# A change to a kernel

A Trainium2 kernel in raw Bass. Each change is traced through the code before it is run; then its result is given, and at the end why.

## The inputs

From the reference program:

~~~python
kernel_name = 'mk_gnn_ffn_d1_gnn_r8_f9ee32'
~~~

The reference program's inputs, by name, type and shape:

~~~text
x: float32 [6250, 256]
src: int32 [200000]
dst: int32 [200000]
edge_type_16: int32 [200000]
L0_gnn_relvectors: float32 [16, 256]
L0_gnn_w_ih: float32 [768, 256]
L0_gnn_w_hh: float32 [768, 256]
L0_gnn_b_ih: float32 [768]
L0_gnn_b_hh: float32 [768]
L0_ffn_Wg: float32 [256, 8]
L0_ffn_bg: float32 [8]
L0_ffn_W1: float32 [8, 256, 512]
L0_ffn_b1: float32 [8, 512]
L0_ffn_W2: float32 [8, 512, 256]
L0_ffn_b2: float32 [8, 256]
~~~

## The kernel

This version passes the check below. Parts that the changes do not touch are left out, as marked.

~~~python
from contextlib import ExitStack
from math import ceil, floor, sqrt
import numpy as np
import concourse.bass as bass
from concourse import mybir
F32 = mybir.dt.float32
BF16 = mybir.dt.bfloat16
F16 = mybir.dt.float16
F32R = mybir.dt.float32r
I32 = mybir.dt.int32
I16 = mybir.dt.int16
U8 = mybir.dt.uint8
# ... lines 13 to 17 left out
N, D, E, R = 6250, 256, 200000, 16
# ... lines 19 to 22 left out
UP = 2048.0
DOWN = 1.0 / UP
BIG = 1.0e6
CH = 128
GC = 4
GE = GC * CH
GROUPS = 392
RT = -(-GROUPS // 128)
# ... lines 31 to 33 left out
PARTS = 3
PD = 2 * D
HEAD = 210
NS = (GROUPS - HEAD) // STEP_G
# ... lines 38 to 42 left out
HI = 49
HIS = HI + 1
ZONES = [(0, 32, 4, 4, 32), (32, 60, 2, 4, 28), (60, 100, 2, 6, 20), (100, 150, 1, 5, 25), (150, 192, 1, 6, 21),
         (192, HEAD, 1, 7, 18)]
WIDTHS = sorted({z[3] for z in ZONES})
AWX = WIDTHS[-1]
GMAX = max(z[4] for z in ZONES)
IOTA = HI * AWX
MERGE = 256
BUFS = 10
SUB = 125
T = 2 * SUB
TILES = N // T
LN_ROWS = 48
# ... lines 57 to 62 stand in the diff
SPACE = 6
PIECES = 3
SLACK = 2000
BOUNDARY = int(N * (GE * HEAD / E) ** 2) // T
LIVE = 3 * T
LAPS = (N - 1) // LIVE
BANDS = 5
BT = TILES // BANDS
TB = 256
RS = 6528
BLOCKS = (2 * N + NE * (TB - 1)) // TB
XR = 6
PADS = TB
# ... lines 76 to 83 left out
    out, at = [], 0
# ... lines 85 to 102 left out
assert HEAD % 2 == 0
# ... lines 104 to 106 left out
def plan():
# ... lines 108 to 118 left out
    for t in range(TILES):
        at = 0
        if t >= BOUNDARY:
            row = GROUPS if t == TILES - 1 else min(GROUPS, ceil(sum(edges_to(t + 1)) / GE))
            at = max(at, row - HEAD + 1)
# ... lines 124 to 142 left out
def band_runs():
    bands = []
    for b in range(BANDS):
        runs = []
# ... lines 147 to 152 left out
    most = max(sum(w for _, _, w in runs) for runs in bands)
    for runs in bands:
        runs[-1][2] += most - sum(w for _, _, w in runs)
# ... lines 156 to 159 left out
    at = 0
# ... lines 161 to 165 left out
def groups_of(h):
    return [g for g in range(len(GROUPED)) if HALF_OF[g] == h]
def bursts_of(h):
    out = []
    for g in groups_of(h):
# ... lines 171 to 175 left out
def stage_of(h, offset):
    return [i for i in range(TILES) if BEGIN[i] + offset == h]
def limits():
    lo, hi = np.zeros(RT * 128), np.full(RT * 128, 4.0 * N)
    for row in range(HEAD, GROUPS):
        read = [t for t, h in zip(ORDER, READ) if h < row - HEAD + 2 and t >= BOUNDARY]
# ... lines 182 to 192 left out
def shape_constants():
# ... lines 194 to 200 left out
    tail = row >= HEAD
# ... lines 202 to 219 left out
def gnn_ffn_kernel(nc, x, src, dst, etype, rel, w_ih, w_hh, b_ih, b_hh, Wg, bg, W1, b1, W2, b2,
                   c_ident, c_ramp, c_cols, c_half, out):
    h_dram = nc.dram_tensor("h_table", [N, PD], F16).ap()
# ... lines 223 to 226 left out
    with ExitStack() as ctx:
        def sb(name, shape, dt=F32):
            return ctx.enter_context(nc.sbuf_tensor(name, shape, dt))
        def sem(name):
            return ctx.enter_context(nc.semaphore(name))
# ... lines 232 to 242 left out
        rels = sb("rels", [R, PARTS, D], BF16)
        wg = sb("wg", [128, KT, NE])
        wg3 = sb("wg3", [128, KT, PARTS, NE], BF16)
# ... lines 246 to 262 left out
        src_t = sb("src_t", [128, GROUPS * GC], I16)
        dst_t = sb("dst_t", [128, GROUPS * GC], I16)
        typ_t = sb("typ_t", [128, GROUPS * GC], U8)
        base_i = sb("base_i", [1, GROUPS - HEAD], I32)
# ... lines 267 to 274 left out
        st = sb("st", [128, LN_J, 6])
        mv = sb("mv", [128, 2, LN_J, 2])
        var = sb("var", [128, 2, LN_J])
        std = sb("std", [128, 2, LN_J])
        rstd = sb("rstd", [128, 2, LN_J])
        nmr = sb("nmr", [128, 2, LN_J])
# ... lines 281 to 285 left out
        with ExitStack() as third:
# ... lines 287 to 289 left out
            late("w_gap", [128, (HI * PD + 2 * HIS * 128 - NE * 4 * WCH) // 2])
# ... lines 291 to 308 left out
        with ExitStack() as first:
            def early(name, shape, dt=F32):
                return first.enter_context(nc.sbuf_tensor(name, shape, dt))
            early("h_place", [128, HI * PD], F16)
# ... lines 313 to 317 left out
            early("xc_gap", [128, (HI * PD + 2 * HIS * 128 + RING_G * GC * PD) // 2 - HI * PD // 2 - 3 * RT * GE - GE - 12 * D - 256])
            xc = early("xc", [128, XB, LN_J, D])
# ... lines 320 to 327 left out
        hs = sb("hs", [128, HI, PD], F16)
        amat = sb("amat", [128, 2, HIS, 128], F16)
        ring = sb("ring", [128, RING_G, GC, PD], F16)
        h_in = sb("h_in", [SUB, 2, PD], F16)
# ... lines 332 to 358 left out
        slo_i = sb("slo_i", [128, HEAD * GC], I16)
        slo = sb("slo", [128, HEAD * GC])
        comb = sb("comb", [128, HEAD * GC])
        acc = sb("acc", [128, KT, ACOLS])
        with ExitStack() as early:
            to_slots = early.enter_context(nc.sbuf_tensor("to_slots", [GMAX, len(WIDTHS), 128], F32))
        s_h = sb("s_h", [128, D], F32R)
        s_l = sb("s_l", [128, D], F32R)
        mergem = sb("mergem", [128, MERGE], F32R)
        wih_h = sb("wih_h", [128, KT, 3 * D], F32R)
        wih_l = sb("wih_l", [128, KT, 3 * D], F32R)
        whh_h = sb("whh_h", [128, KT, 3 * D], F32R)
        whh_l = sb("whh_l", [128, KT, 3 * D], F32R)
        pads = c_cols[:, NCOL + NROWC:].rearrange("p (j q) -> p j q", j=2)
        nat_i = nat[:, :, :, :].bitcast(I32)
# ... lines 374 to 380 stand in the diff
            a_ready a_used a_windows a_group a_moved a_cons a_high a_low a_merged a_added s_groups s_slots
            g_idx g_type g_onehot g_counts g_cts g_agg g_half g_added g_ramp
            h_loaded x_loaded x_stored h_trans hT_ready h_l_ready red_ready hn_done hn_ready r_done r_ready rhn_ready
            z_done z_ready in_done pre_n n_ready gru_ready gru_trans x1_ready var_ready std_ready x2n_ready x2_trans
            x2h_ready x2l_ready scores_done mask_ready ranks_done slots_ready
# ... lines 386 to 394 stand in the diff
         a_ready, a_used, a_windows, a_group, a_moved, a_cons, a_high, a_low, a_merged, a_added, s_groups, s_slots,
         g_idx, g_type, g_onehot, g_counts, g_cts, g_agg, g_half, g_added, g_ramp,
         h_loaded, x_loaded, x_stored, h_trans, hT_ready, h_l_ready, red_ready, hn_done, hn_ready, r_done, r_ready, rhn_ready,
         z_done, z_ready, in_done, pre_n, n_ready, gru_ready, gru_trans, x1_ready, var_ready, std_ready, x2n_ready, x2_trans,
         x2h_ready, x2l_ready, scores_done, mask_ready, ranks_done, slots_ready,
# ... lines 400 to 406 stand in the diff
        gathered = [sem(f"gathered{r}") for r in range(RING_G)]
        scattered = [sem(f"scattered{n}") for n in range(2)]
        x_in = [sem(f"x_in{n}") for n in range(XR)]
        y_added = [sem(f"y_added{n}") for n in range(2)]
        def table_whole(eng):
            for c in range(LN_CH + 1):
                eng.wait_ge(s_hst[c], 16)
        def chunk_rows(c):
            return (128, LN_J) if c < LN_CH else (LN_REST, 1)
        def paths(eng, fast, general):
            eng.wait_ge(s_flag, 1)
            bad = eng.value_load(flag[0:1, 0:1], min_val=0, max_val=4 * RT * GC * 128)
            with eng.If(bad < 1):
# ... lines 420 to 435 left out
        def _(sp):
            def load_chunk(c):
                if c < LN_CH:
                    rows = x[c * LN_J * 128:(c + 1) * LN_J * 128, :].rearrange("(j p) d -> p j d", p=128)
                    sp.dma_start(xc[:, c % XB, :, :], rows).then_inc(s_xc[c % XB], 16)
                else:
                    sp.dma_start(xc[0:LN_REST, c % XB, 0, :], x[128 * LN_ROWS:N, :]).then_inc(s_xc[c % XB], 16)
            load_chunk(0)
            load_chunk(1)
            sp.dma_start(to_slots[:, :, :], c_ramp[0:GMAX, WIN + R:].rearrange("p (w s) -> p w s", s=128)).then_inc(s_const, 16)
            for to, a in ((ident, c_ident), (ramp, c_ramp[:, 0:WIN + R]), (iota, c_half[:, 0:IOTA]), (cols, c_cols[:, 0:NCOL])):
                sp.dma_start(to[:, :], a).then_inc(s_const, 16)
# ... lines 448 to 450 left out
            for n, a in enumerate((dst, src, etype)):
                sp.dma_start(nat_i[:, n, 0:rows, :],
                             a[0:rows * 128 * GE].rearrange("(r p e) -> p r e", p=128, e=GE)).then_inc(s_nat[n], 16)
                if n == 0:
                    sp.wait_ge(s_pads, 1)
# ... lines 456 to 459 left out
                sp.dma_start(nat_i[whole:whole + 1, n, rows, 0:left],
                             a[at:at + left].rearrange("(p e) -> p e", p=1)).then_inc(s_nat[n], 16)
                if n < 2:
                    load_chunk(n + 2)
            for n, w in enumerate((w_ih, w_hh)):
                sp.dma_start(wnat[:, n, :, :], w.rearrange("(m p) d -> p m d", p=128)).then_inc(s_wnat, 16)
            sp.dma_start(bias_rows[0:32, :], b1.rearrange("e (s p) -> (e s) p", p=128)).then_inc(s_wnat, 16)
            sp.dma_start(bias_rows[32:38, :], b_ih.rearrange("(m p) -> m p", p=128)).then_inc(s_wnat, 16)
            sp.dma_start(bias_rows[38:44, :], b_hh.rearrange("(m p) -> m p", p=128)).then_inc(s_wnat, 16)
            sp.dma_start(rel_raw, rel).then_inc(s_rel, 16)
            sp.dma_start(wg[:, :, :], Wg.rearrange("(k p) e -> p k e", p=128)).then_inc(s_weights, 16)
            for j in range(2):
                sp.dma_start(bgb[:, j * NE:(j + 1) * NE], bg.rearrange("(a e) -> a e", a=1).to_broadcast([128, NE])).then_inc(s_weights, 16)
# ... lines 473 to 479 stand in the diff
                    rows_ = h_dram[c * LN_J * 128:(c + 1) * LN_J * 128, :].rearrange("(j p) q -> p j q", p=128)
                    sp.dma_start(rows_, hs[:, c * LN_J:(c + 1) * LN_J, :]).then_inc(s_hst[c], 16)
                else:
                    sp.dma_start(h_dram[128 * LN_ROWS:N, :], hs[0:LN_REST, HI - 1, :]).then_inc(s_hst[c], 16)
            sp.wait_ge(s_base, 1)
            sp.dma_start(base_dram.rearrange("(r p c) -> p r c", r=RT, p=128), place[:, :, :]).then_inc(s_based, 16)
            sp.wait_ge(s_based, 16)
            for first, end, k, aw, size, c in zone_batches():
                zone = base_dram[GC * first:GC * end].rearrange("(c g k) -> g c k", g=size, k=k)
                sp.dma_start(group_i[0:size, c].unsqueeze(2), zone[:, :, 0:1], allow_slow_non_contiguous=True).then_inc(s_groups, 16)
            tail = base_dram.rearrange("(n k) -> n k", k=GC)[HEAD:GROUPS, 0:1]
            sp.dma_start(base_i[0:1, :], tail.rearrange("n k -> k n"), allow_slow_non_contiguous=True).then_inc(s_groups, 16)
            table_whole(sp)
# ... lines 493 to 548 left out
                sp.dma_start(xrows[:, b % XR, :, :], xs_dram[ds(at, TB), :].rearrange("(j p) q -> p j q", p=128)).then_inc(x_in[b % XR], 16)
                if b == 1:
                    sp.dma_start(b2bc[:, :, :].rearrange("p e d -> p (e d)"),
                                 b2.rearrange("e d -> (e d)").rearrange("(a n) -> a n", a=1).to_broadcast([128, NE * D])).then_inc(late_loaded, 16)
            for n in range(2):
                sp.wait_ge(y_added[n], 32 * ((BLOCKS + 1 - n) // 2))
            flat_out = out.rearrange("n d -> (n d)").rearrange("(a m) -> a m", m=1000)
            flat_rows = out_dram[0:N, :].rearrange("n d -> (n d)").rearrange("(a m) -> a m", m=1000)
            sp.dma_start(flat_out, flat_rows).then_inc(out_written, 16)
            sp.wait_ge(out_written, 16)
        @block.gpsimd
        def _(pool):
            nc.gpsimd.memset(acc[:, :, :], 0.0).then_inc(s_zero, 1)
            nc.gpsimd.memset(ones[:, :], 1.0).then_inc(s_ones, 1)
# ... lines 563 to 568 stand in the diff
            def gather(r, slot, g):
                for j in range(GC):
                    nc.gpsimd.indirect_dma_start(
                        out=ring[:, r, j, :], out_offset=None, in_=h_dram,
                        in_offset=bass.IndirectOffsetOnAxis(ap=idx[:, slot, g * GC + j:g * GC + j + 1], axis=0),
                    ).then_inc(gathered[r], 16)
            def scatter(i):
                pool.wait_ge(slots_ready, i + 1)
                for c in range(2):
                    for j in range(2):
                        nc.gpsimd.indirect_dma_start(
                            out=xs_dram, out_offset=bass.IndirectOffsetOnAxis(ap=slots[:, i % 2, c * 2 + j:c * 2 + j + 1], axis=0),
                            in_=xrow[:, i % 2, j, :], in_offset=None).then_inc(scattered[i % 2], 16)
# ... lines 582 to 621 left out
        def _(act):
            def out_table(q):
# ... lines 624 to 626 left out
                o = (src_t, typ_t)[n][:, r * 128 * GC:(r * 128 + g) * GC].rearrange("p (g j) -> p g j", j=GC)
                nc.scalar.activation(o, P[2 + q % 4][:, :].rearrange("p (j g) -> p g j", j=GC)[:, 0:g, :], ACT.Copy).then_inc(s_tr_out, 1)
            def out_weights(q):
                act.wait_ge(s_tr, 3 * RT + q + 1)
                w, m = (wih_h, whh_h)[q // 3], q % 3
                nc.scalar.activation(w[:, :, m * 256:(m + 1) * 256],
                                     P[(6, 7, 2, 3, 4, 5)[q]][:, :].rearrange("p (k m) -> p k m", k=KT), ACT.Copy).then_inc(s_tr_out, 1)
            def roots(c):
                np_, nj = chunk_rows(c)
                act.wait_ge(s_ln_var, c + 1)
                nc.scalar.activation(std[0:np_, c % 2, 0:nj], var[0:np_, c % 2, 0:nj], ACT.Sqrt, scale=DOWN * DOWN).then_inc(s_ln_std, 1)
            roots(0)
            for c in range(LN_CH + 1):
                np_, nj = chunk_rows(c)
                act.wait_ge(s_ln_coef, c + 1)
                for j in range(nj):
                    ins = nc.scalar.activation(xc[0:np_, c % XB, j, :], xc[0:np_, c % XB, j, :], ACT.Identity,
                                               bias=nmr[0:np_, c % 2, j:j + 1], scale=rstd[0:np_, c % 2, j:j + 1])
                ins.then_inc(s_ln_h, 1)
                if c < LN_CH:
                    roots(c + 1)
                act.wait_ge(s_ln_h, c + 1)
                if c == LN_CH:
                    act.wait_ge(s_head, 1)
                nc.scalar.activation(hs[0:np_, c * LN_J:c * LN_J + nj, 0:D], xc[0:np_, c % XB, 0:nj, :], ACT.Copy).then_inc(s_part1, 1)
# ... lines 652 to 659 left out
            def move_group(g):
                b = BATCH_OF[g]
                first, size, aw = BATCHED[b]
                at = g - first
                act.wait_ge(a_group, g + 1)
                if at == 0 and b >= 2:
                    act.wait_ge(a_cons, b - 1)
                s = size - 1 - at
                nc.scalar.activation(amat[:, b % 2, :, s * aw:(s + 1) * aw],
                                     P[2 + g % 2][:, 0:HIS * aw].rearrange("p (h w) -> p h w", w=aw), ACT.Copy).then_inc(a_moved, 1)
# ... lines 670 to 715 left out
            def fast():
                act.wait_ge(s_small, 1)
                move_counts(0)
                for h in range(ENDS):
                    n, s = divmod(h, 2)
                    for i in stage_of(h, 2):
                        bias_hn(i)
                    for i in stage_of(h, 7):
                        root(i)
                    if h + 4 in ADDED_AT:
                        high_sums(ADDED_AT.index(h + 4))
                    bursts = bursts_of(h)
                    for g in bursts[0] if bursts else []:
                        move_group(g)
                    for i in stage_of(h, 0):
                        copy_hT(i)
                    for i in stage_of(h, 2):
                        gate_r(i)
                        if 1 <= i <= WJOBS:
                            high_weights(i - 1)
# ... lines 736 to 745 stand in the diff
                act.wait_ge(s_small, 1)
                for b in range(BANDS):
                    with act.Fori(0, STEPS * BW) as v:
                        act.wait_ge(g_counts, v + (b * (STEPS * BW) + 1))
                        nc.scalar.activation(cts[:, :], P[0][0:R, 256:256 + STEP_G * WIN], ACT.Copy).then_inc(g_cts, 1)
                    for i in range(b * BT, b * BT + BT):
                        copy_hT(i)
                        bias_hn(i)
                        gate_r(i)
                        if 1 <= i <= WJOBS:
                            high_weights(i - 1)
                        gate_n(i)
                        gate_z(i)
# ... lines 759 to 788 left out
        def _(dve):
            count = [0]
            def link(ins):
                count[0] += 1
                ins.then_inc(dve_chain, 1)
                dve.wait_ge(dve_chain, count[0])
            nc.vector.memset(zero[:, :], 0.0)
            nc.vector.memset(nat[:, 1:3, RT - 1, :], 0.0)
            nc.vector.memset(nat_i[:, 0, RT - 1, :], -1).then_inc(s_pads, 1)
            nc.vector.memset(hs[96:128, HI - 1, :], 0.0).then_inc(s_head, 1)
            def statistics(c):
                np_, nj = chunk_rows(c)
                b = c % 2
                dve.wait_ge(s_xc[c % XB], 16 * (c // XB + 1))
                for j in range(nj):
                    ins = nc.vector.bn_stats(st[0:np_, j, :], xc[0:np_, c % XB, j, :])
# ... lines 805 to 808 left out
                nc.vector.tensor_scalar_add(var[0:np_, b, 0:nj], mv[0:np_, b, 0:nj, 1], EPS).then_inc(s_ln_var, 1)
            def coefficients(c):
                np_, nj = chunk_rows(c)
                b = c % 2
                dve.wait_ge(s_ln_std, c + 1)
                if c >= 2:
                    dve.wait_ge(s_ln_h, c - 1)
                link(nc.vector.reciprocal(rstd[0:np_, b, 0:nj], std[0:np_, b, 0:nj]))
                nc.vector.scalar_tensor_tensor(nmr[0:np_, b, 0:nj], mv[0:np_, b, 0:nj, 0], -1.0, rstd[0:np_, b, 0:nj],
                                               ALU.mult, ALU.mult).then_inc(s_ln_coef, 1)
                dve.wait_ge(s_ln_coef, c + 1)
            def rest(c):
                np_, nj = chunk_rows(c)
                dve.wait_ge(s_part1, c + 1)
                at = hs[0:np_, c * LN_J:c * LN_J + nj, :]
                nc.vector.tensor_tensor(at[:, :, D:PD], xc[0:np_, c % XB, 0:nj, :], at[:, :, 0:D], ALU.subtract).then_inc(s_rest1, 1)
# ... lines 825 to 833 left out
            def first_targets():
                link(nc.vector.tensor_scalar(tmin[:, :], nat[:, 0, RT - 1, :], 0.0, BIG, ALU.is_lt, ALU.mult))
# ... lines 836 to 838 left out
            def bases():
                dve.wait_ge(s_const, 16 * 5)
# ... lines 841 to 843 left out
                link(nc.vector.tensor_tensor(max2[:, :, :], max2[:, :, :], is_two.unsqueeze(2).to_broadcast([128, RT, 2]), ALU.mult))
                link(nc.vector.tensor_tensor(max4[:, :], max4[:, :], is_four, ALU.mult))
# ... lines 846 to 848 left out
                link(nc.vector.tensor_tensor(base4[:, :, :], base4[:, :, :], each(w_less), ALU.subtract))
# ... lines 850 to 858 left out
                link(nc.vector.tensor_tensor(lap[:, :, :], lap[:, :, :], each(lap_row), ALU.mult))
                link(nc.vector.tensor_tensor(lap[:, :, :], base4[:, :, :], lap[:, :, :], ALU.subtract))
                link(nc.vector.tensor_tensor(place[:, :, :], lap[:, :, :], each(off_row), ALU.add))
                nc.vector.tensor_copy(ident16[:, :], ident[:, :]).then_inc(s_base, 1)
                dve.wait_ge(s_violb, 1)
                link(nc.vector.tensor_scalar(ok[:, :], P[0][:, 0:1], 0.5, None, ALU.is_lt))
                nc.vector.tensor_copy(flag[:, :], P[0][0:1, 0:1])
                link(nc.vector.tensor_scalar(base_, base_, ok[:, 0:1], None, ALU.mult))
                nc.vector.tensor_tensor(chunks, chunks, base_.unsqueeze(2).to_broadcast([128, RT * GC, CH]), ALU.subtract).then_inc(s_natd, 1)
            def targets():
                for r in range(RT):
                    g = min(128, GROUPS - r * 128)
                    dve.wait_ge(s_tr, 2 * RT + r + 1)
# ... lines 872 to 883 stand in the diff
                link(nc.vector.tensor_copy(wg3[:, :, 1, :], wg_rest[:, :, :]))
                link(nc.vector.tensor_tensor(wg3[:, :, 2, :], wg_rest[:, :, :], wg3[:, :, 1, :], ALU.subtract))
                nc.vector.tensor_scalar(bgb[:, :], bgb[:, :], UP, None, ALU.mult)
                nc.vector.memset(ones3[:, :], 1.0)
                nc.vector.tensor_copy(carry[:, :], rowc[:, 0:NE])
                dve.wait_ge(s_tr_out, 2 * RT + 6)
                for q in range(6):
                    (low_w, high_w), m = ((wih_l, wih_h), (whh_l, whh_h))[q // 3], q % 3
                    nc.vector.tensor_tensor(low_w[:, :, m * 256:(m + 1) * 256],
                                            P[(6, 7, 2, 3, 4, 5)[q]][:, :].rearrange("p (k m) -> p k m", k=KT),
                                            high_w[:, :, m * 256:(m + 1) * 256], ALU.subtract)
                dve.wait_ge(s_bias, 1)
                link(nc.vector.tensor_copy(bias[:, :], P[1][:, 0:44]))
                link(nc.vector.tensor_tensor(half_rz[:, :], bihc[:, 0:4], bhhc[:, 0:4], ALU.add))
                nc.vector.tensor_scalar(half_rz[:, :], half_rz[:, :], 0.5, None, ALU.mult).then_inc(s_small, 1)
                dve.wait_ge(s_zero, 1)
                dve.wait_ge(s_groups, 16 * (len(ZONES) + 1))
            statistics(0)
            statistics(1)
            coefficients(0)
            statistics(2)
# ... lines 905 to 916 stand in the diff
            rest(3)
# ... lines 918 to 926 stand in the diff
            nc.vector.memset(ok[:, :], 0.0).then_inc(s_flag, 1)
            def lay_indices(n):
                col = (HEAD + STEP_G * n) * GC
                nc.vector.tensor_copy(idx[:, n % IDXR, :], src_t[:, col:col + SC]).then_inc(idx_ready, 1)
            def build(n):
                col = (HEAD + STEP_G * n) * GC
                nc.vector.tensor_tensor(onehot[:, n % 2, :, :],
                                        dst_t[:, col:col + SC].unsqueeze(2).to_broadcast([128, SC, WIN]),
                                        ramp[:, 0:WIN].unsqueeze(1).to_broadcast([128, SC, WIN]), ALU.is_equal)
                nc.vector.tensor_tensor(onetype[:, n % 2, :, :],
                                        typ_t[:, col:col + SC].unsqueeze(2).to_broadcast([128, SC, R]),
                                        ramp[:, WIN:WIN + R].unsqueeze(1).to_broadcast([128, SC, R]), ALU.is_equal).then_inc(onehots, 1)
            places = {}
            def find_places(n):
                for g in range(STEP_G):
                    m = STEP_G * n + g
                    places[m] = dve.value_load(base_i[0:1, m:m + 1], min_val=RING0, max_val=RING0 + LIVE - 1)
            def add_sums(n):
                for g in range(STEP_G):
                    m = STEP_G * n + g
                    dve.wait_ge(agg_done, STEP_G * (n + 1))
                    if m:
                        dve.wait_ge(acc_added, m)
                    w = acc[:, :, ds(places[m], WIN)]
# ... lines 951 to 960 stand in the diff
                for first, end, k, aw, size, c in zone_batches():
                    r = slice(GC * first, GC * end)
                    ins = nc.vector.scalar_tensor_tensor(comb[:, r], comb[:, r], aw / 128.0, dst_t[:, r], ALU.mult, ALU.add)
                link(ins)
            def head_slots():
                dve.wait_ge(s_slots, 1)
                link(nc.vector.tensor_tensor(slot_at[:, :], P[4][:, 0:BATCHES], slot_less, ALU.add))
            def head_windows(pair, aw):
                col = SC * (HEAD // 2 - 1 - pair)
                if pair >= 2:
                    last = max(g for g in range(len(GROUPED)) if HEAD // 2 - 1 - GROUPED[g][0] // 2 <= pair - 2)
                    dve.wait_ge(a_group, last + 1)
                nc.vector.tensor_tensor(wone[:, pair % 2, :, 0:aw],
# ... lines 974 to 978 left out
            def head_build(g):
                row, c, k, aw = GROUPED[g]
                pair = HEAD // 2 - 1 - row // 2
# ... lines 982 to 984 left out
                for n in range(k):
# ... lines 986 to 988 left out
                    nc.vector.tensor_scalar(lone[:, (seq + n) % BUFS, :], iota[:, 0:128], slo[:, col:col + 1], None, ALU.is_equal)
                    nc.vector.tensor_scalar(cone[:, (seq + n) % BUFS, 0:HI * aw], iota[:, 0:HI * aw], comb[:, col:col + 1], None, ALU.is_equal).then_inc(a_ready, 1)
            def low_sums(b):
# ... lines 992 to 996 left out
                link(nc.vector.tensor_tensor(s_l[0:used, :], P[1 + 3 * (b % 2)][0:used, 0:D], s_h[0:used, :], ALU.subtract))
                nc.vector.tensor_tensor(s_l[0:used, :], P[1 + 3 * (b % 2)][0:used, D:PD], s_l[0:used, :], ALU.add).then_inc(a_low, 1)
            def head_add(b):
# ... lines 1000 to 1002 left out
                begun = sum(h <= ADDED_AT[b] for h in READ)
# ... lines 1004 to 1008 left out
            def take_sums(i, at, clear):
# ... lines 1010 to 1013 left out
                link(nc.vector.tensor_scalar(red_h[:, :, :], sums, DOWN, None, ALU.mult))
                nc.vector.scalar_tensor_tensor(red_l[:, :, :], sums, DOWN, red_h[:, :, :], ALU.mult, ALU.subtract).then_inc(red_ready, 1)
# ... lines 1016 to 1018 left out
            def fast_sums(i):
# ... lines 1020 to 1023 left out
                if t <= BOUNDARY:
                    dve.wait_ge(a_added, sum(at < h for at in ADDED_AT))
# ... lines 1026 to 1034 left out
            def low_h(i):
                dve.wait_ge(hT_ready, i + 1)
                nc.vector.scalar_tensor_tensor(h_l[:, :, :].rearrange("p k t -> p (k t)"), P[6][:, 0:KT * T], DOWN,
                                               h_h[:, :, :].rearrange("p k t -> p (k t)"), ALU.mult, ALU.subtract).then_inc(h_l_ready, 1)
            def add_rhn(i):
                dve.wait_ge(r_ready, i + 1)
                dve.wait_ge(hn_ready, i + 1)
                nc.vector.scalar_tensor_tensor(oT[:, :, :], rT[:, :, :], 1.0, oT[:, :, :], ALU.add, ALU.mult).then_inc(rhn_ready, 1)
            def add_in(i):
# ... lines 1044 to 1046 left out
                nc.vector.scalar_tensor_tensor(flat_o, flat_o, 0.5, P[7][:, 0:KT * T], ALU.mult, ALU.add).then_inc(pre_n, 1)
            def blend(i):
                dve.wait_ge(n_ready, i + 1)
                link(nc.vector.tensor_tensor(oT[:, :, :], h_h[:, :, :], rT[:, :, :], ALU.subtract))
                link(nc.vector.tensor_tensor(oT[:, :, :], oT[:, :, :], h_l[:, :, :], ALU.add))
                dve.wait_ge(z_ready, i + 1)
                link(nc.vector.scalar_tensor_tensor(oT[:, :, :], zT[:, :, :], 1.0, oT[:, :, :], ALU.add, ALU.mult))
                nc.vector.scalar_tensor_tensor(oT[:, :, :], oT[:, :, :], 0.5, rT[:, :, :], ALU.mult, ALU.add).then_inc(gru_ready, 1)
# ... lines 1055 to 1067 left out
            def second_norm(i, t):
# ... lines 1069 to 1073 left out
                for j in range(2):
                    ins = nc.vector.tensor_scalar(xrow[:, i % 2, j, 0:D], x1[:, j, :], mv[0:SUB, 0, j, 0:1], rstd[0:SUB, 0, j:j + 1],
                                                  ALU.subtract, ALU.mult)
                ins.then_inc(x2n_ready, 1)
            def low_x2(i):
                dve.wait_ge(x2h_ready, i + 1)
                nc.vector.tensor_tensor(x2l[:, :, :].rearrange("p k t -> p (k t)"), P[5][:, 0:KT * T],
                                        x2h[:, :, :].rearrange("p k t -> p (k t)"), ALU.subtract).then_inc(x2l_ready, 1)
            def choose(i):
                dve.wait_ge(scores_done, i + 1)
                by = P[5][0:SUB, 0:2 * PARTS * NE].rearrange("p (j a e) -> p j a e", j=2, a=PARTS)
# ... lines 1085 to 1099 left out
            def number(i):
# ... lines 1101 to 1104 left out
                link(nc.vector.tensor_tensor(prod[:, :, :, :], m12[:, :, :, :], pos[:, :, :].unsqueeze(1).to_broadcast([SUB, 2, 2, NE]), ALU.mult))
# ... lines 1106 to 1115 left out
            def weight_diag():
# ... lines 1117 to 1119 left out
                link(nc.vector.tensor_scalar(wtop[:, :].bitcast(I32), wtop[:, :].bitcast(I32), 0x7F800000, None, ALU.bitwise_and))
                nc.vector.tensor_scalar(wdiag[:, :], ident[0:3, 0:3], wtop[:, 0:1], None, ALU.mult).then_inc(w_diag, 1)
            def weight_scales():
                dve.wait_ge(w_spread, 1)
                link(nc.vector.tensor_copy(wpow[:, :], P[5][:, 0:3]))
                nc.vector.tensor_scalar(gbound[:, 0:1], wpow[:, 0:1], 1024.0, None, ALU.mult)
                link(nc.vector.tensor_scalar(gbound[:, 1:2], wpow[:, 2:3], 4.0, None, ALU.mult))
# ... lines 1127 to 1129 left out
                nc.vector.tensor_scalar(s1_up, gbound[:, 0:1], 2.0 ** 14, None, ALU.mult)
                nc.vector.tensor_scalar(s2_up, gbound[:, 1:2], 2.0 ** 14, None, ALU.mult)
                nc.vector.tensor_scalar(z_down, wpow[:, 0:1], DOWN * 2.0 ** -14, None, ALU.mult)
                nc.vector.tensor_scalar(g_up, gbound[:, 3:4], 2.0 ** 15, None, ALU.mult)
                link(nc.vector.tensor_tensor(y_down, wpow[:, 1:2], gbound[:, 2:3], ALU.mult))
                nc.vector.tensor_scalar(y_down, y_down, 2.0 ** -29, None, ALU.mult).then_inc(w_scales, 1)
                dve.wait_ge(w_scales, 1)
            def low_weights(job):
                dve.wait_ge(w_high, job + 1)
                nc.vector.scalar_tensor_tensor(parts[:, 1, :], raw[:, :], (s1_up, s2_up)[job // NE], parts[:, 0, :],
                                               ALU.mult, ALU.subtract).then_inc(w_low, 1)
            before_paths = count[0]
            def fast():
# ... lines 1143 to 1147 left out
                for h in range(ENDS):
# ... lines 1149 to 1156 left out
                    mine = groups_of(h)
                    for i in stage_of(h, 2):
                        low_h(i)
                    for i in stage_of(h, 4):
                        add_rhn(i)
                    for i in stage_of(h, 5):
# ... lines 1163 to 1165 left out
                    for i in stage_of(h, 12):
# ... lines 1167 to 1169 left out
                    for i in stage_of(h, 2):
                        fast_sums(i)
                    for i in stage_of(h, 6):
                        blend(i)
                    for i in stage_of(h, 10):
                        low_x2(i)
                    for i in stage_of(h, 12):
# ... lines 1177 to 1181 left out
                    if h + 2 in ADDED_AT:
                        low_sums(ADDED_AT.index(h + 2))
                    if h in ADDED_AT:
                        head_add(ADDED_AT.index(h))
                    for i in stage_of(h, 7):
                        residual(i)
                    for i in stage_of(h, 8):
# ... lines 1189 to 1199 left out
            def general():
# ... lines 1201 to 1224 left out
                for b in range(BANDS):
                    runs = RUNS[b]
                    per_step = BW + len(runs)
                    with dve.Fori(0, STEPS // RING_S) as q:
                        dve.nop(nofuse=True)
                        nc.vector.tensor_copy(idx[:, 0:RING_S, :].rearrange("p r c -> p (r c)"),
                                              src_t[:, ds(q * (RING_S * SC), RING_S * SC)]).then_inc(g_idx, 1)
# ... lines 1232 to 1274 left out
            def after(ins):
                late[0] += 1
                ins.then_inc(late_chain, 1)
                dve.wait_ge(late_chain, late[0])
            def tables():
# ... lines 1280 to 1284 left out
                after(nc.vector.tensor_tensor(n_e, carry[0:1, :], first, ALU.subtract))
# ... lines 1286 to 1288 left out
                after(nc.vector.tensor_tensor(wide, lower, n_b.unsqueeze(1).to_broadcast([1, NE, NE]), ALU.mult))
# ... lines 1290 to 1292 left out
                of, before, past, rest, row, which = [brow[:, n, :] for n in range(6)]
# ... lines 1294 to 1296 left out
                after(nc.vector.tensor_scalar(which, blocks, -float(TB), None, ALU.mult))
                after(nc.vector.tensor_tensor(step[:, 0:NE - 1], carry[0:1, 1:NE], carry[0:1, 0:NE - 1], ALU.subtract))
                after(nc.vector.scalar_tensor_tensor(step, n_b, float(TB), step, ALU.mult, ALU.add))
                after(nc.vector.tensor_tensor(len_[:, :, :], le[:, :, :], step.unsqueeze(1).to_broadcast(shape), ALU.mult))
                after(nc.vector.tensor_scalar(row, which, carry[0:1, 0:1], float(-TB), ALU.add, ALU.add))
                nc.vector.tensor_scalar(past, of, float(NE) - 0.5, float(NE * RS), ALU.is_ge, ALU.mult)
# ... lines 1303 to 1307 left out
            def first_blocks():
# ... lines 1309 to 1312 left out
                after(nc.vector.tensor_tensor(len_[:, :, :], le[:, :, :], n_b.unsqueeze(1).to_broadcast(shape), ALU.mult))
                nc.vector.tensor_scalar(dead, of, float(NE) - 0.5, None, ALU.is_ge)
                after(nc.vector.tensor_reduce(earlier, len_[:, :, :], AX, ALU.add))
                after(nc.vector.tensor_tensor(dead, dead, blocks, ALU.mult))
# ... lines 1317 to 1327 left out
            def low_rows(b):
                dve.wait_ge(xh_ready, b + 1)
                nc.vector.tensor_tensor(xl[:, b % 2, :, :].rearrange("p k t -> p (k t)"), P[5][:, :],
                                        xh[:, b % 2, :, :].rearrange("p k t -> p (k t)"), ALU.subtract).then_inc(xl_ready, 1)
            def low_g(b):
                for q in range(2):
                    dve.wait_ge(g_high, 2 * b + q + 1)
                    nc.vector.scalar_tensor_tensor(gl[:, b % 2, 2 * q:2 * q + 2, :], gT[:, b % 2, 2 * q:2 * q + 2, :], g_up,
                                                   gh[:, b % 2, 2 * q:2 * q + 2, :], ALU.mult, ALU.subtract).then_inc(g_low, 1)
            def give(b):
# ... lines 1338 to 1342 left out
                nc.vector.scalar_tensor_tensor(yo[:, b % 2, :, :], P[6 + b % 2][:, :].rearrange("p (j d) -> p j d", j=2), y_down,
                                               b2bc[:, ds(which[b], 1), :].to_broadcast([128, 2, D]), ALU.mult, ALU.add).then_inc(y_out, 1)
# ... lines 1345 to 1359 left out
        def _(pe):
            q = 0
            for n in (1, 2, 0):
                if n:
                    pe.wait_ge(s_natf, n)
                else:
                    pe.wait_ge(s_ones, 1)
# ... lines 1367 to 1369 left out
                for r in range(RT):
                    if q >= 4:
                        pe.wait_ge(s_tr_out, q - 3)
# ... lines 1373 to 1376 left out
            pe.wait_ge(s_wnat, 16 * 5)
# ... lines 1378 to 1389 left out
            pe.wait_ge(s_tr_out, q - RT)
            def relations():
                for part in range(PARTS):
                    for f in range(KT):
                        nc.tensor.matmul(P[0][:, f * STEP_G * WIN:(f + 1) * STEP_G * WIN], rels[:, part, f * 128:(f + 1) * 128],
                                         cts[:, :], start=(part == 0 and f == 0), stop=False)
            def products(r, k, g):
                for f in range(KT):
                    to = P[0][:, (f * STEP_G + g) * WIN:(f * STEP_G + g + 1) * WIN]
                    for part in range(2):
                        at = part * D + f * 128
                        for j in range(GC):
                            ins = nc.tensor.matmul(to, ring[:, r * STEP_G + g, j, at:at + 128], onehot[:, k, g * GC + j, :],
                                                   start=False, stop=(g == STEP_G - 1 and f == KT - 1 and part == 1 and j == GC - 1))
# ... lines 1404 to 1426 left out
            def chunk_of(g):
                row, c, k, aw = GROUPED[g]
                pair = HEAD // 2 - 1 - row // 2
# ... lines 1430 to 1450 left out
            def head_piece(b, n, pieces, m, of):
# ... lines 1452 to 1458 left out
                for hi in range(HI * (n * of + m) // (pieces * of), HI * (n * of + m + 1) // (pieces * of)):
                    nc.tensor.matmul(both, amat[:, b % 2, hi, 0:used], hs[:, hi, :], start=(hi == 0), stop=False)
                if n == pieces - 1 and m == of - 1:
                    for part in range(PARTS):
                        ins = nc.tensor.matmul(to, amat[0:R, b % 2, HI, 0:used], rels[:, part, :], start=False, stop=(part == PARTS - 1))
# ... lines 1464 to 1472 left out
            def transpose_h(i):
# ... lines 1474 to 1476 left out
                for k in range(KT):
                    for j in range(2):
                        at = k * T + j * SUB
                        for part in range(2):
                            ins = nc.tensor.matmul(P[6][:, at:at + SUB], h_in[:, j, part * D + k * 128:part * D + (k + 1) * 128],
                                                   ident16[0:SUB, 0:SUB], start=(part == 0), stop=(part == 1))
# ... lines 1483 to 1493 left out
            def gate_hn(i):
                pe.wait_ge(h_l_ready, i + 1)
                if i:
                    pe.wait_ge(pre_n, i)
                gate(P[7], 2 * D, "h").then_inc(hn_done, 1)
# ... lines 1499 to 1516 left out
            def transpose_x2(i):
                pe.wait_ge(x2n_ready, i + 1)
                for k in range(KT):
                    for j in range(2):
                        at = k * T + j * SUB
                        ins = nc.tensor.transpose(P[5][:, at:at + SUB], xrow[:, i % 2, j, k * 128:(k + 1) * 128], ident[0:SUB, 0:SUB])
                ins.then_inc(x2_trans, 1)
            def score(i):
                pe.wait_ge(x2l_ready, i + 1)
                for j in range(2):
                    ops = [(a, k) for k in range(KT) for a in (x2h, x2l)]
                    for n, (a, k) in enumerate(ops):
                        ins = nc.tensor.matmul(P[5][0:SUB, j * PARTS * NE:(j + 1) * PARTS * NE], a[:, k, j * SUB:(j + 1) * SUB],
                                               wg3[:, k, :, :].rearrange("p a e -> p (a e)"), start=(n == 0), stop=(n == len(ops) - 1))
                ins.then_inc(scores_done, 1)
            def rank(i):
                pe.wait_ge(mask_ready, i + 1)
                above, every = tri[0:SUB, 0:SUB], tri[0:SUB, 128:128 + SUB]
                for n, ops in enumerate((((above, 0),), ((above, 1), (every, 0)), ((every, 0), (every, 1)))):
                    for m, (a, j) in enumerate(ops):
                        ins = nc.tensor.matmul(P[5][0:SUB, 64 + n * NE:64 + (n + 1) * NE], a, mask[:, j, :],
                                               start=(m == 0), stop=(m == len(ops) - 1))
                ins.then_inc(ranks_done, 1)
# ... lines 1540 to 1544 left out
                nc.tensor.matmul(P[5][:, 0:3], ones3[:, :], wdiag[:, :], start=True, stop=True).then_inc(w_spread, 1)
            def fast():
                pe.wait_ge(s_small, 1)
                pe.wait_ge(s_groups, 16 * (len(ZONES) + 1) + 1)
                for first, end, k, aw, size, c in zone_batches():
                    ins = nc.tensor.matmul(P[4][:, c], to_slots[0:size, WIDTHS.index(aw), :], group_f[0:size, c], start=True, stop=True)
                ins.then_inc(s_slots, 1)
                next_counts(0)
                for h in range(ENDS):
                    n, s = divmod(h, 2)
                    bursts = bursts_of(h)
                    for i in stage_of(h, 0):
                        transpose_h(i)
                    for i in stage_of(h, 6):
# ... lines 1559 to 1576 stand in the diff
                        score(i)
                    of = max(len(bursts), 1)
                    for m in range(of):
                        if h in PIECE_AT:
# ... lines 1581 to 1586 stand in the diff
                        merge(ADDED_AT.index(h + 2))
                    if h == WJOBS + 3:
                        weight_transpose()
                    if h == WJOBS + 4:
                        weight_spread()
                    if h == max(PIECE_AT):
                        pe.wait_ge(a_cons, BATCHES)
                        pe.nop(nofuse=True).then_inc(head_free, 1)
            def general():
                pe.wait_ge(s_small, 1)
                pe.nop(nofuse=True).then_inc(head_free, 1)
                weight_transpose()
                weight_spread()
                for b in range(BANDS):
# ... lines 1601 to 1616 left out
                    for i in range(b * BT, b * BT + BT):
                        transpose_h(i)
                        gate_hn(i)
# ... lines 1620 to 1625 left out
                        rank(i)
# ... lines 1627 to 1697 left out
~~~

## The check

Each version is built for the chip and then run in the instruction-level simulator with its race detector on. The run must end, and the outputs must be finite and agree with the reference within bounds. A version can fail by a data race, a semaphore race, a deadlock, NaN or inf, wrong values, a read of memory that it has not written, or a refusal by the build. The simulator fills memory that was never written with NaN and refuses most reads of bytes that still belong to an earlier tile.

## Change 1, to the kernel above

~~~diff
--- before.py
+++ after.py
@@ -57,6 +57,7 @@
 LN_J = 8
 LN_CH = LN_ROWS // LN_J
 LN_REST = N - 128 * LN_ROWS
+POOL_RESTS = (0, 2, 4)
 XB = 4
 HALVES = 2 * NS
 FREE_FROM = HALVES - 28
@@ -374,7 +375,7 @@
         rel_raw, rel_rest = comb[0:R, 0:D], slo[0:R, 0:D]
         P = [ctx.enter_context(nc.psum_tensor(f"P{b}", [128, 512], F32)) for b in range(8)]
         names = """
-            s_const s_ones s_pads s_wnat s_weights s_rel s_ln_var s_ln_std s_ln_coef s_ln_h s_part1 s_rest1 s_natf
+            s_const s_ones s_pads s_wnat s_weights s_rel s_ln_var s_ln_std s_ln_coef s_ln_h s_part1 s_rest1 s_rest2 s_keys s_natf
             s_viol s_violb s_natd s_base s_based s_tr s_dst_out s_tr_out s_flag s_bias s_zero s_small s_init
             s_head
             idx_ready onehots counts_done cts_ready agg_done acc_added
@@ -386,9 +387,9 @@
             raw_loaded w_maxed w_tops w_trans w_diag w_spread w_scales w_high w_low w_stored w_loaded
             head_free tab_ready late_loaded
             tx_done xh_ready xl_ready w1_ready l1_done gelu_done g_high g_low l2_done y_out firsts_ready
-            out_written dve_chain late_chain
+            out_written dve_chain late_chain pool_chain
         """.split()
-        (s_const, s_ones, s_pads, s_wnat, s_weights, s_rel, s_ln_var, s_ln_std, s_ln_coef, s_ln_h, s_part1, s_rest1, s_natf,
+        (s_const, s_ones, s_pads, s_wnat, s_weights, s_rel, s_ln_var, s_ln_std, s_ln_coef, s_ln_h, s_part1, s_rest1, s_rest2, s_keys, s_natf,
          s_viol, s_violb, s_natd, s_base, s_based, s_tr, s_dst_out, s_tr_out, s_flag, s_bias, s_zero, s_small, s_init,
          s_head,
          idx_ready, onehots, counts_done, cts_ready, agg_done, acc_added,
@@ -400,7 +401,7 @@
          raw_loaded, w_maxed, w_tops, w_trans, w_diag, w_spread, w_scales, w_high, w_low, w_stored, w_loaded,
          head_free, tab_ready, late_loaded,
          tx_done, xh_ready, xl_ready, w1_ready, l1_done, gelu_done, g_high, g_low, l2_done, y_out, firsts_ready,
-         out_written, dve_chain, late_chain) = [sem(n) for n in names]
+         out_written, dve_chain, late_chain, pool_chain) = [sem(n) for n in names]
         s_nat = [sem(f"s_nat{n}") for n in range(3)]
         s_xc = [sem(f"s_xc{c}") for c in range(XB)]
         s_hst = [sem(f"s_hst{c}") for c in range(LN_CH + 1)]
@@ -473,7 +474,10 @@
             for to, a in ((tri, c_half[:, IOTA:IOTA + 256]), (rowc, c_cols[:, NCOL:NCOL + NROWC])):
                 sp.dma_start(to[:, :], a).then_inc(s_weights, 16)
             for c in range(LN_CH + 1):
-                sp.wait_ge(s_rest1, c + 1)
+                if c in POOL_RESTS:
+                    sp.wait_ge(s_rest2, POOL_RESTS.index(c) + 1)
+                else:
+                    sp.wait_ge(s_rest1, c + 1 - sum(n < c for n in POOL_RESTS))
                 if c + XB <= LN_CH:
                     load_chunk(c + XB)
                 if c < LN_CH:
@@ -563,6 +567,27 @@
             for c in range(2):
                 pool.wait_ge(s_nat[c + 1], 16 * 3)
                 nc.gpsimd.tensor_copy(nat[:, c + 1, :, :], nat_i[:, c + 1, :, :]).then_inc(s_natf, 1)
+            made = [0]
+            def pool_link(ins):
+                made[0] += 1
+                ins.then_inc(pool_chain, 1)
+                pool.wait_ge(pool_chain, made[0])
+            def rest(c):
+                pool.wait_ge(s_part1, c + 1)
+                at = hs[:, c * LN_J:c * LN_J + LN_J, :]
+                nc.gpsimd.tensor_tensor(at[:, :, D:PD], xc[:, c % XB, :, :], at[:, :, 0:D], ALU.subtract).then_inc(s_rest2, 1)
+            rest(0)
+            rest(2)
+            pool.wait_ge(s_rel, 16)
+            pool_link(nc.gpsimd.tensor_scalar(rel_rest, rel_raw, UP, None, ALU.mult))
+            for part in range(PARTS):
+                pool_link(nc.gpsimd.tensor_copy(rels[:, part, :], rel_rest))
+                if part + 1 < PARTS:
+                    pool_link(nc.gpsimd.tensor_tensor(rel_rest, rel_rest, rels[:, part, :], ALU.subtract))
+            rest(4)
+            pool.wait_ge(s_keys, 1)
+            nc.gpsimd.tensor_copy(slo[:, :], slo_i[:, :])
+            nc.gpsimd.tensor_tensor(comb[:, :], src_t[:, 0:HEAD * GC], slo_i[:, :], ALU.subtract).then_inc(s_keys, 1)
             pool.wait_ge(s_tr, 3 * RT + 6)
             pool.wait_ge(s_bias, 1)
             table_whole(pool)
@@ -736,10 +761,10 @@
                     for i in stage_of(h, 4):
                         gate_z(i)
                         gate_n(i)
+                    for g in groups_of(h)[len(bursts[0]):] if bursts else []:
+                        move_group(g)
                     for i in stage_of(h, 8):
                         high_x2(i)
-                    for g in groups_of(h)[len(bursts[0]):] if bursts else []:
-                        move_group(g)
                     if s == 1 and n + 1 < NS:
                         move_counts(n + 1)
             def general():
@@ -872,12 +897,7 @@
                     nc.vector.tensor_copy(dst_t[:, r * 128 * GC:(r * 128 + g) * GC].rearrange("p (g j) -> p g j", j=GC),
                                           P[2 + r % 4][:, :].rearrange("p (j g) -> p g j", j=GC)[:, 0:g, :]).then_inc(s_dst_out, 1)
             def small_weights():
-                dve.wait_ge(s_rel, 16)
-                link(nc.vector.tensor_scalar(rel_rest, rel_raw, UP, None, ALU.mult))
-                for part in range(PARTS):
-                    link(nc.vector.tensor_copy(rels[:, part, :], rel_rest))
-                    if part + 1 < PARTS:
-                        link(nc.vector.tensor_tensor(rel_rest, rel_rest, rels[:, part, :], ALU.subtract))
+                dve.wait_ge(s_keys, 2)
                 dve.wait_ge(s_weights, 16 * 5)
                 link(nc.vector.tensor_copy(wg3[:, :, 0, :], wg[:, :, :]))
                 link(nc.vector.tensor_tensor(wg_rest[:, :, :], wg[:, :, :], wg3[:, :, 0, :], ALU.subtract))
@@ -905,12 +925,10 @@
             coefficients(1)
             statistics(3)
             coefficients(2)
-            rest(0)
             edge_windows()
             rest(1)
             coefficients(3)
             statistics(4)
-            rest(2)
             coefficients(4)
             statistics(5)
             coefficients(5)
@@ -918,9 +936,10 @@
             first_targets()
             statistics(6)
             coefficients(6)
-            rest(4)
             rest(5)
             rest(6)
+            dve.wait_ge(s_tr_out, RT)
+            nc.vector.tensor_scalar(slo_i[:, :], src_t[:, 0:HEAD * GC], 127, None, ALU.bitwise_and).then_inc(s_keys, 1)
             bases()
             targets()
             dve.wait_ge(s_tr_out, 2 * RT)
@@ -951,10 +970,6 @@
                     got = P[0][:, 0:KT * STEP_G * WIN].rearrange("p (k g n) -> p k g n", k=KT, g=STEP_G)[:, :, g, :]
                     nc.vector.tensor_tensor(w, got, w, ALU.add).then_inc(acc_added, 1)
             def head_keys():
-                n = HEAD * GC
-                link(nc.vector.tensor_scalar(slo_i[:, :], src_t[:, 0:n], 127, None, ALU.bitwise_and))
-                nc.vector.tensor_copy(slo[:, :], slo_i[:, :])
-                link(nc.vector.tensor_tensor(comb[:, :], src_t[:, 0:n], slo_i[:, :], ALU.subtract))
                 for first, end, k, aw, size, c in zone_batches():
                     ins = nc.vector.tensor_copy(group_f[0:size, c], group_i[0:size, c])
                 ins.then_inc(s_groups, 1)
@@ -1559,18 +1574,12 @@
                         transpose_gru(i)
                     if bursts:
                         head_burst(bursts[0])
-                    for i in stage_of(h, 8):
-                        transpose_x2(i)
-                    for i in stage_of(h, 11):
-                        rank(i)
                     if s == 0 and n < NS:
                         sums(n)
                     for i in stage_of(h, 2):
                         gate_r(i)
                     for i in stage_of(h, 3):
                         gate_in(i)
-                    for i in stage_of(h, 1):
-                        gate_hn(i)
                     for i in stage_of(h, 3):
                         gate_z(i)
                     for i in stage_of(h, 10):
@@ -1581,6 +1590,12 @@
                             head_piece(*PIECE_AT[h], m, of)
                         if m + 1 < len(bursts):
                             head_burst(bursts[m + 1])
+                    for i in stage_of(h, 1):
+                        gate_hn(i)
+                    for i in stage_of(h, 8):
+                        transpose_x2(i)
+                    for i in stage_of(h, 11):
+                        rank(i)
                     if s == 1 and n + 1 < NS:
                         next_counts(n + 1)
                     if h + 2 in ADDED_AT:
~~~

### Trace

1. Hunks in order.
- `POOL_RESTS = (0, 2, 4)`: new constant.
- Semaphores `s_rest2`, `s_keys`, `pool_chain`: added to the string and the tuple at matching places.
- SP loop: waits split between `s_rest2` and `s_rest1`.
- Pool: `rest(0)`, `rest(2)`, `rest(4)` (`xc`, `hs`), the `rels` split (`comb`, `slo`), then `slo` and `comb`.
- ACT `fast`: the later `move_group` calls go before `high_x2`.
- DVE: `small_weights` loses the `rels` work and waits for `s_keys` 2; three rests go; `slo_i` moves ahead of `bases()`; `head_keys` keeps only the group and comb steps.
- PE `fast`: `gate_hn` (P[7]), `transpose_x2` and `rank` (P[5]) go after the pieces and bursts.

2. SP counts. LN_CH = 6, so c = 0..6. c=0 waits for `s_rest2` 1, c=2 for 2, c=4 for 3. c=1 waits for `s_rest1` 2-1=1, c=3 for 4-2=2, c=5 for 6-3=3, c=6 for 7-3=4. DVE still runs rest(1), rest(3), rest(5), rest(6), in that order: 1, 2, 3, 4. Both totals are exact.

3. Can the start-up deadlock? `statistics(4)` waits for `s_xc[0]` 32, hence load_chunk(4), hence Pool `rest(0)`, which needs `s_part1` 1. ACT gives that after `s_ln_coef` 1, and `roots(1)` needs only `statistics(1)`. `statistics(5)` needs DVE `rest(1)`, issued before it. `statistics(6)` needs Pool `rest(2)`, hence `s_part1` 3, hence `coefficients(2)`, already issued. Pool's `s_rel` wait stands between `rest(2)` and `rest(4)`; SP issues that DMA before its chunk loop. No loop arises.

4. Buffer reuse in `xc`. Chunk 4 overwrites slot 0 only after `s_rest2` 1, the completion of Pool's read. Chunk 6 overwrites slot 2 after `s_rest2` 2. Chunks 0, 2 and 4 are full 128-row chunks, so Pool's `[:, c * LN_J:c * LN_J + LN_J, :]` is right; the short chunk 6 stays on DVE. Pool reads `at[:, :, 0:D]` after `s_part1` c+1, the increment on ACT's write of it. All operands are SBUF, which GPSIMD may touch, and elementwise arithmetic there is legal.

5. `rels`. `rel_raw` is `comb[0:R, 0:D]` and `rel_rest` is `slo[0:R, 0:D]`. Pool waits for `s_rel` 16, and every step goes through `pool_link`: 1 + 3 + 2 = 6 increments, each waited for. All of them work on partitions 0 to 15. The later overwrite of `slo` and `comb` therefore follows every read of the raw rows. PE reads `rels` after `s_small`, which DVE gives after `s_keys` 2, later than these on Pool.

6. `s_keys`. DVE raises it to 1 on the `slo_i` write, Pool waits for 1 and raises it to 2, and DVE waits for 2. Pool's increment cannot occur before DVE's, so neither wait can be met by a different increment. The moved read of `src_t` needs its source: PE transposes n = 1 first, and ACT's `(src_t, typ_t)[n]` gives the first RT = 4 increments of `s_tr_out`. `dve.wait_ge(s_tr_out, RT)` covers all of `src_t`. Those transposes need `s_natf` 1, which Pool gave before its rests; the dst pass, which needs the violation work, is last. ACT's exact calls in that stretch are left out; `coefficients(6)` precedes the DVE wait, so the norm loop is not held up.

7. The `slo` copy carries no increment. Does the consumer see it? The next Pool instruction raises `s_keys`. The Trainium skill (GPSIMD Engine Reference) says each core starts N+1 when it has finished its share of N, and completion needs all eight cores. Completion of the `comb` instruction thus follows every core's `slo` share. Both use the same partitions, and neither reads the other's output. The warning there about partitions written by a different core does not apply.

8. Overlays: `amat` and `ring` share space with the early tensors. Pool's last `xc` read, `rest(4)`, precedes its `s_keys` increment. DVE, then ACT and PE through `s_small`, follow it. Pool's own gathers follow `table_whole`, which needs all SP stores. `head_keys` updates `comb` in place only after `small_weights`' wait, judging by the group wait at that function's end; the call itself is left out.

9. PE reorder, P[7]. Tiles appear to be `SPACE = 6` halves apart; the code enforcing it is left out. In one half the offsets present then differ by at least 6. `gate_hn` (1) does not meet `gate_in` or `gate_z` (3) in a half, so their relative order is unchanged. It waits for `pre_n` i and `h_l_ready`; `low_h` on DVE is at its half B+2. Running PE's bursts first frees buffers for DVE sooner. ACT's `bias_hn` comes in half B+2, after PE's half B+1.

10. P[5]. `score` (10) now precedes `transpose_x2` (8) and `rank` (11) in the text, but offsets 2, 1 and 3 apart cannot share a half. Per tile: transpose at B+8, score at B+10 behind `x2l_ready`, rank at B+11 behind `mask_ready`. The next transpose is at B+14 or later and waits for `x2n_ready`, which DVE gives after `number` of the tile before. The weight transposes keep their place after all three.

11. ACT against PE: in a half with offset 8, ACT now waits for the later bursts' `a_group`, then for `x2_trans`. PE issues those bursts, then the transpose. The orders match, and `a_cons` comes from pieces that PE also issues before it.

12. Could rank's move close a cycle through Pool? `sums(n)` now precedes `rank` in half B+11, and `scatter(i)` waits for `slots_ready`, which needs `rank`. A cycle would need Pool to place `scatter(i)` before the gathers of that n. That loop is left out. Gathers run ahead through `ring`, and rank only moved within its half, so nothing printed closes a cycle.

13. DVE `number` (B+12) waits for `rank` at the end of PE's half B+11. What PE runs before it needs builds of half B+11, which DVE has already passed. `choose` at B+12 precedes `number` on DVE, so `mask_ready` arrives.

14. Weighing: the counts are exact and no cycle is shown. The riskiest new access is Pool's read of `xc` and write of `slo`/`comb`, closed by `s_rest2` at SP and `dve.wait_ge(s_keys, 2)`. Remaining doubt lies in hidden waits on `s_rest1` and in Pool's scatter order. The forecast is a pass.

Verdict before the run: it passes the check (chance of passing: 79 in 100).

### Result

The version was refused by the build.

~~~text
AssertionError: tensor_tensor on nc.gpsimd: subtract with in0 dt.int16, in1 dt.int16 and out dt.float32 has no Pool-engine datapath: with a floating-point out the Pool engine runs only pow, or add, subtract and mult on floating-point inputs (neuron-cc: NCC_IBIR766 "the Pool engine only supports pow/add/subtract/mult for float TensorTensor", or NCC_IXCG966 / NCC_IXCG083 when in0 is a 32- or 64-bit integer); use nc.vector.tensor_tensor
  line 1710, in kernel: gnn_ffn_kernel(nc, *args, out)
  line 563, in gnn_ffn_kernel: @block.gpsimd
  line 590, in _: nc.gpsimd.tensor_tensor(comb[:, :], src_t[:, 0:HEAD * GC], slo_i[:, :], ALU.subtract).then_inc(s_keys, 1)
~~~

## Trying a fix

The message refuses Pool's `tensor_tensor` at line 590: a subtract of two int16 inputs into a float32 output. As the message puts it, with a floating-point output, Pool subtracts only floating-point inputs. `src_t` and `slo_i` are declared `I16`, `comb` has the default `F32`. The change moved this subtract from `head_keys` on DVE to Pool, keeping its operands; the refusal comes while building, before any event order matters. The other Pool subtracts read F32 with F16 or BF16. A repair has to give both inputs as floats. `slo` already is the float form of `slo_i`; copying `src_t` into `comb` supplies the other, without a new tensor. Both copies must be waited for before the in-place subtract, through `pool_link`. Returning the subtract to DVE would undo the change's purpose.

~~~diff
--- before.py
+++ after.py
@@ -587,6 +587,7 @@
             rest(4)
             pool.wait_ge(s_keys, 1)
-            nc.gpsimd.tensor_copy(slo[:, :], slo_i[:, :])
-            nc.gpsimd.tensor_tensor(comb[:, :], src_t[:, 0:HEAD * GC], slo_i[:, :], ALU.subtract).then_inc(s_keys, 1)
+            pool_link(nc.gpsimd.tensor_copy(slo[:, :], slo_i[:, :]))
+            pool_link(nc.gpsimd.tensor_copy(comb[:, :], src_t[:, 0:HEAD * GC]))
+            nc.gpsimd.tensor_tensor(comb[:, :], comb[:, :], slo[:, :], ALU.subtract).then_inc(s_keys, 1)
             pool.wait_ge(s_tr, 3 * RT + 6)
             pool.wait_ge(s_bias, 1)
~~~

The subtract now has float32 inputs and output, a form Pool runs, and int16 values are exact in float32, so the keys are unchanged. `pool_link` counts two more increments and waits for each, which orders both copies before the subtract; `s_keys` still ends at 2. No space is added. The refusal stopped the build before any simulation, so a hidden overlay of `slo_i` or `slo` with `xc`, or a hidden wait, may still fail. A pass is likelier. Chance of passing: 77 in 100.

The patched version passed the check.

The run confirms that float inputs remove the refusal and that the keys and order hold in simulation; the version was not run on a chip. The patch cures the fault for the check, at one more Pool instruction and one wait too many: waiting on the later copy covers the earlier one. "would undo the change's purpose" overstates: a return to DVE would take back that one move, not the moved rests or `rels` split. "A repair has to give both inputs as floats" is too wide; the message itself names `nc.vector.tensor_tensor` as another repair.

## Why change 1 failed

The deciding rule comes from the build's message: on Pool, whether a `tensor_tensor` has a datapath depends on its input and output dtypes together, not on the operation alone. Before the change the engine protected these lines: `head_keys` ran the same subtraction as `nc.vector.tensor_tensor`, to which this rule does not apply.

On a chip. The build refuses this version, so no program exists and nothing reaches a chip.

The trace in hindsight. Step 7 left out the deciding check. It opens with "The `slo` copy carries no increment" and examines only ordering and partitions, never the dtypes of the subtraction that ends the block. Step 4 had written "elementwise arithmetic there is legal", which is too broad: its own case is legal because `xc` is float32 and `hs` is float16, and nothing similar was checked for `comb`. Step 14 then placed the remaining doubt in hidden waits and in Pool's scatter order, while the refused line and the dtypes of its operands were printed.

The declarations of `src_t`, `slo_i` and `comb` were printed and were enough to raise the question. The Trainium skill says in its GPSIMD Engine Reference that integer add on that engine is exact when both inputs and the output share one 32-bit integer dtype, and that the ordinary elementwise path computes in fp32. That should have prompted a dtype check.

Step 7's reasoning on order does hold. By it, the patched version's wait on the copy into `comb` already covers the `slo` copy before it. The counts in steps 2, 5 and 6 recount correctly.

To carry over. When a `tensor_tensor` is moved from `nc.vector` to `nc.gpsimd`, write down the dtype of both inputs and of the output. With a floating-point output, Pool runs only `pow`, or, as the message puts it, add, subtract and mult on floating-point inputs. For add, subtract and mult on two integer inputs with such an output, convert them with a `tensor_copy` first; leave any other operation with a floating-point output, apart from `pow`, on `nc.vector`.
